# A change to a kernel

A Trainium2 kernel in raw Bass. Each change is traced through the code before it is run; then its result is given, and at the end why.

## The inputs

From the reference program:

~~~python
kernel_name = 'mk_seq_preln_d2_jaxref_r8_1d0784'
~~~

The reference program's inputs, by name, type and shape:

~~~text
L0_attn_x: float32 [2, 1024, 128]
L0_attn_Wq: float32 [128, 128]
L0_attn_Wk: float32 [128, 128]
L0_attn_Wv: float32 [128, 128]
L0_attn_Wo: float32 [128, 128]
L0_attn_W_gamma: float32 [16]
L0_attn_b_gamma: float32 [16]
L0_attn_W_lambda: float32 [16]
L0_attn_b_lambda: float32 [16]
L0_ffn_router_w: float32 [16, 128]
L0_ffn_bias: float32 [16]
L0_ffn_gate_w: float32 [16, 128, 128]
L0_ffn_up_w: float32 [16, 128, 128]
L0_ffn_down_w: float32 [16, 128, 128]
L0_ffn_sh_gate_w: float32 [128, 256]
L0_ffn_sh_up_w: float32 [128, 256]
L0_ffn_sh_down_w: float32 [256, 128]
L1_attn_A: float32 [128, 128]
L1_attn_B: float32 [128, 128]
L1_attn_C: float32 [128, 128]
L1_attn_gamma: float32 [128]
L1_attn_beta: float32 [128]
L1_ffn_q_w: float32 [128, 128]
L1_ffn_q_b: float32 [128]
L1_ffn_k_w: float32 [128, 64]
L1_ffn_k_b: float32 [64]
L1_ffn_v_w: float32 [128, 64]
L1_ffn_v_b: float32 [64]
L1_ffn_o_w: float32 [128, 128]
L1_ffn_o_b: float32 [128]
L1_ffn_router_w: float32 [128, 8]
L1_ffn_router_b: float32 [8]
L1_ffn_w1: float32 [8, 128, 256]
L1_ffn_b1: float32 [8, 256]
L1_ffn_w2: float32 [8, 256, 128]
L1_ffn_b2: float32 [8, 128]
~~~

## The kernel

This version passes the check below. Parts that the changes do not touch are left out, as marked.

~~~python
from contextlib import ExitStack
import concourse.bass as bass
from concourse import mybir
F32 = mybir.dt.float32
I32 = mybir.dt.int32
F16 = mybir.dt.float16
BF16 = mybir.dt.bfloat16
ALU = mybir.AluOpType
ACT = mybir.ActivationFunctionType
AX = mybir.AxisListType.X
B, T, D = 2, 1024, 128
P = 128
NT = B * T // P
TB = T // P
CH = 512
NC = B * T // CH
H1, DK = 16, 8
E0, NG, TKG, K0, NSH = 16, 4, 2, 4, 2
WR = 4
SEG = 256
SEGS = T // SEG
H3, KPH = 16, 4
LAT = H3 * KPH
E1, TOPK = 8, 2
HG = 4
NHG = H3 // HG
# ... lines 27 to 32 stand in the diff
    def __call__(self, ins):
        self.n += 1
        ins.then_inc(self.sem, 1)
        self.eng.wait_ge(self.sem, self.base + self.n)
        return ins
def rsqrt(nc, link, y, x, t):
    link(nc.vector.tensor_scalar(y.bitcast(I32), x.bitcast(I32), 1, None, ALU.logical_shift_right))
    link(nc.vector.tensor_scalar(y.bitcast(I32), y.bitcast(I32), -1.0, RSQRT_SEED, ALU.mult, ALU.add))
    for _ in range(3):
        link(nc.vector.tensor_tensor(t, y, y, ALU.mult))
        link(nc.vector.scalar_tensor_tensor(out=t, in0=x, scalar=-0.5, in1=t, op0=ALU.mult, op1=ALU.mult))
        link(nc.vector.scalar_tensor_tensor(out=y, in0=t, scalar=1.5, in1=y, op0=ALU.add, op1=ALU.mult))
def ln_moments(nc, link, stats, small):
    mean, rstd, dif, cv = (small[:, k, :] for k in range(4))
    nc.vector.tensor_tensor(dif, stats[:, :, 1], stats[:, :, 4], ALU.subtract)
    nc.vector.tensor_tensor(mean, stats[:, :, 1], stats[:, :, 4], ALU.add)
    link(nc.vector.tensor_tensor(cv, stats[:, :, 2], stats[:, :, 5], ALU.add))
    nc.vector.tensor_scalar(mean, mean, 0.5, None, ALU.mult)
    nc.vector.tensor_scalar(cv, cv, 1.0 / D, LN_EPS, ALU.mult, ALU.add)
    link(nc.vector.tensor_tensor(dif, dif, dif, ALU.mult))
    link(nc.vector.scalar_tensor_tensor(out=cv, in0=dif, scalar=0.25, in1=cv, op0=ALU.mult, op1=ALU.add))
    rsqrt(nc, link, rstd, cv, dif)
def layer_norm(nc, link, dst, src, stats, small, done, n=NT):
    for i in range(n):
        ins = nc.vector.bn_stats(stats[:, i, :], src[:, i, :])
    link(ins)
    ln_moments(nc, link, stats, small)
    for i in range(n):
        nc.vector.tensor_scalar(dst[:, i, :], src[:, i, :], small[:, 0, i:i + 1], small[:, 1, i:i + 1],
                                ALU.subtract, ALU.mult).then_inc(done, 1)
def seg_tiles(c):
    n = SEG // P
    return [b * TB + c * n + q for b in range(B) for q in range(n)]
def build(nc, a, out, stage):
    ctx = ExitStack()
    with ctx:
        def sb(name, shape, dt=F32):
            return ctx.enter_context(nc.sbuf_tensor(name, shape, dt))
        def sem(name):
            return ctx.enter_context(nc.semaphore(name))
        banks = ctx.enter_context(nc.psum_tensor("banks", [P, 8, 512], F32))
        ps = [banks[:, i, :] for i in range(8)]
        m = {
            "x": sb("x", [P, NT, D]), "xn": sb("xn", [P, NT, D]), "xT": sb("xT", [P, B * T]),
            "stats": sb("stats", [P, NT, 6]), "small": sb("small", [P, 4, NT]),
            "ident": sb("ident", [P, P]), "banks": banks,
        }
        g = {"ld_x": [sem(f"ld_x{i}") for i in range(NC)], "ld_id": sem("ld_id")}
        with ExitStack() as own:
            gated_recurrence(nc, own, a, m, g, ps)
        with ExitStack() as both:
            m["wt"] = both.enter_context(nc.sbuf_tensor("wt", [P, WR, 3, D], F32))
            m["comb"] = both.enter_context(nc.sbuf_tensor("comb", [P, NT, E0], F32))
            if stage >= 2:
                with ExitStack() as own:
                    grouped_experts(nc, own, a, m, g, ps)
            if stage >= 3:
                with ExitStack() as own:
                    gelu_recurrence(nc, own, a, m, g, ps)
        if stage >= 4:
            with ExitStack() as own:
                attention_experts(nc, own, a, m, g, ps)
        stored = sem("stored")
        with nc.Block() as block:
            @block.sync
            def _(sp):
                o = out.rearrange("b (i p) d -> p (b i) d", p=P)
                for c in range(NC):
                    sp.dma_start(o[:, 4 * c:4 * c + 4, :], m["x"][:, 4 * c:4 * c + 4, :]).then_inc(stored, 16)
                sp.wait_ge(stored, 16 * NC)
def scoped(nc, own):
    def sb(name, shape, dt=F32):
        return own.enter_context(nc.sbuf_tensor(name, shape, dt))
    def sem(name):
        return own.enter_context(nc.semaphore(name))
    return sb, sem
def gated_recurrence(nc, own, a, m, g, ps):
    sb, sem = scoped(nc, own)
    x, xn, xT, stats, small, ident = (m[k] for k in ("x", "xn", "xT", "stats", "small", "ident"))
    wT = sb("wT", [P, 3, D])
    wk_rep = sb("wk_rep", [P, DK, P])
    wo_rep = sb("wo_rep", [P, DK, D])
    par = sb("par", [P, 4, H1])
    qT = sb("qT", [P, B * T])
# ... lines 117 to 125 left out
    S = sb("S", [P, 2, T])
    qS = sb("qS", [P, 2, T])
    ld_w, ld_p, ld_o = sem("a_ld_w"), sem("a_ld_p"), sem("a_ld_o")
# ... lines 129 to 137 left out
    with nc.Block() as block:
        @block.sync
        def _(sp):
            xin = a["x"].rearrange("b (i p) d -> p (b i) d", p=P)
            for c in range(NC):
                sp.dma_start(x[:, 4 * c:4 * c + 4, :], xin[:, 4 * c:4 * c + 4, :]).then_inc(g["ld_x"][c], 16)
            for k, name in enumerate(("W_gamma", "b_gamma", "W_lambda", "b_lambda")):
                src = a[name].rearrange("(o h) -> o h", o=1)
                sp.dma_start(par[:, k, :], src.broadcast_to([P, H1])).then_inc(ld_p, 16)
        @block.scalar
        def _(act):
            act.dma_start(ident[:], a["ident"]).then_inc(g["ld_id"], 16)
            for k, name in enumerate(("WkT", "WqT", "WvT")):
                act.dma_start(wT[:, (1, 0, 2)[k], :], a[name]).then_inc(ld_w, 16)
# ... lines 152 to 154 left out
            for c in range(NC):
                act.wait_ge(xT_ps, 4 * c + 4)
                nc.scalar.copy(xT[:, CH * c:CH * c + CH], ps[c][:]).then_inc(xT_done, 1)
# ... lines 158 to 161 left out
            for c in range(NC):
                for k, dst in enumerate((qT, vT)):
                    act.wait_ge(proj, 2 * c + k + 1)
                    nc.scalar.copy(dst[:, CH * c:CH * c + CH], ps[4 + (2 * c + k) % 4][:]).then_inc(proj_out, 1)
# ... lines 166 to 169 left out
            nc.scalar.copy(rho_x[:].rearrange("p i (h v) -> p (i h) v", v=DK), spread(gat[:, 2])).then_inc(rho_spread, 1)
            for c in range(NC):
                act.wait_ge(exp_ps, 2 * c + 1)
                nc.scalar.copy(rhoE[:, CH * c:CH * c + CH], ps[2 * (c % 2)][:]).then_inc(rho_out, 1)
        @block.gpsimd
        def _(pool):
            pool.wait_ge(ld_w, 48)
            for j in range(DK):
                src = wT[:, 1, j::DK].rearrange("p (h o) -> p h o", o=1).broadcast_to([P, H1, DK])
                nc.gpsimd.tensor_copy(wk_rep[:, j, :].rearrange("p (h v) -> p h v", v=DK), src).then_inc(rep, 1)
# ... lines 180 to 190 left out
        def _(pe):
            pe.wait_ge(g["ld_id"], 16)
            for i in range(NT):
                pe.wait_ge(xn_done, i + 1)
                nc.tensor.transpose(ps[i // 4][:, P * (i % 4):P * (i % 4) + P], xn[:, i, :], ident[:]).then_inc(xT_ps, 1)
            pe.wait_ge(ld_w, 48)
# ... lines 197 to 208 left out
            for c in range(NC):
# ... lines 210 to 215 left out
                for k in range(2):
                    for i in range(4):
                        mm = nc.tensor.transpose(ps[2 * (c % 2) + k][:, P * i:P * i + P],
                                                 (rho_x, g_x)[k][:, 4 * c + i, :], ident[:])
                    mm.then_inc(exp_ps, 1)
# ... lines 221 to 225 left out
            def key_column(n):
                if n >= 2:
                    pe.wait_ge(w_done, n - 1)
                for h in range(2):
                    c = T * (n // DK) + CH * h
                    mm = nc.tensor.matmul(ps[2 * (n % 2) + h][:], wk_rep[:, n % DK, :], xT[:, c:c + CH],
                                          start=True, stop=True)
                mm.then_inc(k_ps, 1)
            key_column(0)
            for n in range(B * DK):
# ... lines 236 to 239 left out
                for i in range(TB):
                    mm = nc.tensor.matmul(ps[4 + 2 * b + i // 4][:, P * (i % 4):P * (i % 4) + P],
                                          qS[:, n % 2, P * i:P * i + P], wo_rep[:, j, :],
                                          start=(j == 0 and i % 4 == 0), stop=(j == DK - 1), skip_group_check=True)
                mm.then_inc(o_ps, 1)
        @block.vector
        def _(ve):
# ... lines 247 to 250 left out
            for c in range(NC):
# ... lines 252 to 254 left out
                nc.vector.tensor_reduce(s2[:, 4 * c:4 * c + 4, :],
                                        ksq[:, 4 * c:4 * c + 4, :].rearrange("p i (h j) -> p i h j", j=DK),
                                        AX, ALU.add).then_inc(s_done, 1)
# ... lines 258 to 266 left out
            for k in range(2):
                link(nc.vector.tensor_tensor(gat[:, k], s1[:], bc(2 * k), ALU.mult))
                ins = nc.vector.tensor_tensor(gat[:, k], gat[:, k], bc(2 * k + 1), ALU.add)
                if k == 0:
                    link(ins)
            ins.then_inc(z_done, 1)
# ... lines 273 to 286 left out
            for n in range(B * DK):
                b = n // DK
                ve.wait_ge(k_ps, n + 1)
                for h in range(2):
                    ins = nc.vector.tensor_tensor(w[:, n % 2, CH * h:CH * h + CH],
                                                  uT[:, T * b + CH * h:T * b + CH * h + CH],
                                                  ps[2 * (n % 2) + h][:], ALU.mult)
                ins.then_inc(w_done, 1)
# ... lines 295 to 297 left out
                nc.vector.tensor_tensor_scan(S[:, n % 2, :], rhoE[:, T * b:T * b + T], w[:, n % 2, :], 0.0,
                                             ALU.mult, ALU.add).then_inc(S_done, 1)
            for b in range(B):
                ve.wait_ge(o_ps, DK * (b + 1))
                for h in range(2):
                    i = TB * b + 4 * h
                    xs = x[:, i:i + 4, :].rearrange("p i d -> p (i d)")
                    nc.vector.tensor_tensor(xs, xs, ps[4 + 2 * b + h][:], ALU.add)
def turn_tiles(nc, eng, ps, src, ident, ready, turned, first=0):
    for i in range(first, first + NT):
        eng.wait_ge(ready, i + 1)
        nc.tensor.transpose(ps[i // 4][:, P * (i % 4):P * (i % 4) + P], src[:, i, :], ident[:]).then_inc(turned, 1)
def grouped_experts(nc, own, a, m, g, ps):
    sb, sem = scoped(nc, own)
    x, xn, xT, stats, small, ident = (m[k] for k in ("x", "xn", "xT", "stats", "small", "ident"))
    wt, comb = m["wt"], m["comb"]
    wsh = sb("b_wsh", [P, NSH, 3, D])
    rw = sb("b_rw", [P, E0])
# ... lines 316 to 323 left out
    tot = sb("b_tot", [P, NT])
    th = sb("b_th", [P, 2, CH])
    act_ = sb("b_act", [P, 2, CH])
    ld_c, ld_s, ld_w = sem("b_ld_c"), sem("b_ld_s"), [sem(f"b_ld_w{j}") for j in range(WR)]
    dve, xn_done, xT_ps, xT_done = sem("b_dve"), sem("b_xn"), sem("b_xT_ps"), sem("b_xT")
    logit, esig = sem("b_logit"), sem("b_esig")
    h_ps, u_ps, th_done, hu_done, y_ps, acc_done = (sem("b_" + n) for n in ("h", "u", "th", "hu", "y", "acc"))
    gtmp = sem("b_gtmp")
    SHARED = NSH * NC
    first = xT[:].rearrange("p (b t) -> p b t", b=B)[:, :, 0:SEG]
    with nc.Block() as block:
        @block.sync
        def _(sp):
            sp.dma_start(rw[:], a["router0"]).then_inc(ld_c, 16)
            sp.dma_start(bias[:], a["bias0"].rearrange("(o e) -> o e", o=1).broadcast_to([P, E0])).then_inc(ld_c, 16)
            sp.dma_start(low_e[:].rearrange("p i j -> p (i j)"),
                         a["low_e"].rearrange("(o e) -> o e", o=1).broadcast_to([P, E0 * E0])).then_inc(ld_c, 16)
            sp.dma_start(low_g[:].rearrange("p i j -> p (i j)"),
                         a["low_g"].rearrange("(o e) -> o e", o=1).broadcast_to([P, NG * NG])).then_inc(ld_c, 16)
            for k in range(NSH):
                sp.dma_start(wsh[:, k].rearrange("p m c -> p (m c)"), a["moe0"][E0 + k]).then_inc(ld_s, 16)
            w = a["moe0"][0:E0].rearrange("(f k) r c -> k f r c", k=WR)
            for j in range(WR):
                sp.dma_start(wt[:, j].rearrange("p m c -> p (m c)"), w[j, 0]).then_inc(ld_w[j], 16)
            with nc.sync.Fori(1, E0 // WR) as f:
                for j in range(WR):
                    sp.wait_ge(y_ps, f * WR + (SHARED - WR + j + 1))
                    sp.dma_start(wt[:, j].rearrange("p m c -> p (m c)"),
                                 w[j, bass.ds(f, 1)].rearrange("o r c -> r (o c)")).then_inc(ld_w[j], 16)
        @block.scalar
        def _(act):
            for c in range(NC):
                act.wait_ge(xT_ps, 4 * c + 4)
                nc.scalar.copy(xT[:, CH * c:CH * c + CH], ps[c][:]).then_inc(xT_done, 1)
# ... lines 358 to 361 left out
            def half_tanh(n, k):
                act.wait_ge(h_ps, n + 1)
# ... lines 364 to 369 left out
        def _(pe):
            turn_tiles(nc, pe, ps, xn, ident, xn_done, xT_ps)
            pe.wait_ge(ld_c, 64)
            pe.wait_ge(xT_done, NC)
            for i in range(NT):
                mm = nc.tensor.matmul(ps[4][:, E0 * i:E0 * i + E0], xT[:, P * i:P * i + P], rw[:], start=True, stop=True)
            mm.then_inc(logit, 1)
            pe.wait_ge(esig, 1)
            def up(n, k, w, cols):
                pe.wait_ge(hu_done, n + 1)
                nc.tensor.matmul(ps[k][:], w[:, 0, :], cols, start=True, stop=True).then_inc(h_ps, 1)
                nc.tensor.matmul(ps[2 + k][:], w[:, 1, :], cols, start=True, stop=True).then_inc(u_ps, 1)
            def down(n, k, w):
                pe.wait_ge(hu_done, n + 3)
                pe.wait_ge(acc_done, n + 1)
                for i in range(4):
                    mm = nc.tensor.matmul(ps[4 + k][:, P * i:P * i + P], act_[:, k, P * i:P * i + P],
                                          w[:, 2, :], start=True, stop=True)
                mm.then_inc(y_ps, 1)
# ... lines 389 to 394 left out
            pe.wait_ge(ld_w[0], 16)
            up(SHARED, 0, wt[:, 0], first)
            down(SHARED - 1, 1, wsh[:, NSH - 1])
            with nc.tensor.Fori(0, E0 // WR - 1) as f:
                for j in range(WR):
                    nxt = (j + 1) % WR
                    pe.wait_ge(ld_w[nxt], f * 16 + (16 if j + 1 < WR else 32))
                    up(f * WR + (SHARED + j + 1), (j + 1) % 2, wt[:, nxt], first)
                    down(f * WR + (SHARED + j), j % 2, wt[:, j])
            for j in range(WR):
                n = SHARED + E0 - WR + j
                if j + 1 < WR:
                    pe.wait_ge(ld_w[j + 1], 16 * (E0 // WR))
# ... lines 408 to 410 left out
        def _(ve):
            link = Chain(ve, dve)
            nc.vector.memset(tot[:], 0.0).then_inc(hu_done, 2)
            nc.vector.memset(rk[:], 0.0).then_inc(acc_done, 2)
# ... lines 415 to 446 left out
            def silu(n, k):
                ve.wait_ge(th_done, n + 1)
                nc.vector.scalar_tensor_tensor(out=act_[:, k, :], in0=th[:, k, :], scalar=1.0, in1=ps[k][:],
                                               op0=ALU.add, op1=ALU.mult).then_inc(gtmp, 1)
# ... lines 451 to 453 left out
            def accumulate(n, k, tiles, weight):
                ve.wait_ge(y_ps, n + 1)
                ve.wait_ge(acc_done, n + 2)
                for q, i in enumerate(tiles):
                    ins = nc.vector.scalar_tensor_tensor(out=x[:, i, :], in0=ps[4 + k][:, P * q:P * q + P],
                                                         scalar=weight(i), in1=x[:, i, :], op0=ALU.mult, op1=ALU.add)
                ins.then_inc(acc_done, 1)
            def shared(n):
                accumulate(n, n % 2, range(4 * (n % NC), 4 * (n % NC) + 4), lambda i: 0.5)
            def expert(n, k, e):
                accumulate(n, k, seg_tiles(0), lambda i: comb[:, i, bass.ds(e, 1)])
# ... lines 465 to 477 left out
def ranks(nc, link, out, val, scratch, low, n):
# ... lines 479 to 481 left out
    own = val.rearrange("p t (i o) -> p t i o", o=1).broadcast_to([P, NT, n, n])
# ... lines 483 to 488 left out
def gelu_recurrence(nc, own, a, m, g, ps):
    sb, sem = scoped(nc, own)
    x, xn, xT, stats, small, ident = (m[k] for k in ("x", "xn", "xT", "stats", "small", "ident"))
    wt, comb = m["wt"], m["comb"]
# ... lines 493 to 496 left out
    GATE, TANH, UP, GATED, HIDDEN, DOWN, ADD = 0, 2, 4, 3, 7, 10, 12
# ... lines 498 to 513 left out
    ld_a, ld_w = sem("c_lda"), [sem(f"c_ld_w{j}") for j in range(WR)]
# ... lines 515 to 519 left out
    y_ps, nrm = sem("c_y"), sem("c_nrm")
# ... lines 521 to 527 left out
    with nc.Block() as block:
        @block.sync
        def _(sp):
            for k, name in enumerate(("AT", "BT", "CT")):
                sp.dma_start(wABC[:, k, :], a[name]).then_inc(ld_a, 16)
            for k, name in enumerate(("gamma", "beta")):
                sp.dma_start(gb[:, k, :], a[name].rearrange("(o e) -> o e", o=1).broadcast_to([P, D])).then_inc(ld_a, 16)
            w = a["moe0"][0:E0].rearrange("(f k) r c -> k f r c", k=WR)
            with nc.sync.Fori(0, SEGS - 1) as c:
                with nc.sync.Fori(0, E0 // WR) as f:
                    for j in range(WR):
                        sp.wait_ge(down_ps, c * (4 * E0) + f * (4 * WR) + 4 * (j + 1))
                        sp.dma_start(wt[:, j].rearrange("p m c -> p (m c)"),
                                     w[j, bass.ds(f, 1)].rearrange("o r c -> r (o c)")).then_inc(ld_w[j], 16)
        @block.scalar
        def _(act):
            nc.scalar.preload_act_table(ACT.Gelu)
            def chunk(c, beside):
                act.wait_ge(nxT_ps, c + 1)
                nc.scalar.copy(nxT[:].rearrange("p b t -> p (b t)"), ps[0][:]).then_inc(nxT_done, 1)
# ... lines 548 to 584 left out
        def _(pe):
# ... lines 586 to 591 left out
            def beside_step(s, c, r, tiles):
                j, w = s // SLOT, s % SLOT
                before = tiles + 4 * j
                if GATE <= w < GATE + 4 or UP <= w < UP + 4:
                    up = w >= UP
                    i = w % 4
                    if w == GATE:
                        pe.wait_ge(ld_w[j], c * (16 * (E0 // WR)) + r * 16 + 16)
# ... lines 600 to 602 left out
                    nc.tensor.matmul(ps[2 * up + i // 2][:, P * (i % 2):P * (i % 2) + P], wt[:, j, int(up), :],
                                     xT[:, bass.ds(t, P)], start=True, stop=True).then_inc(up_ps if up else gate_ps, 1)
# ... lines 605 to 609 left out
            def chunk(c, beside):
                for i in range(4):
                    pe.wait_ge(nx_done, c * 4 + (i + 1))
                    mm = nc.tensor.transpose(ps[0][:, P * i:P * i + P], nx[:, i, :], ident[:])
                mm.then_inc(nxT_ps, 1)
# ... lines 615 to 634 left out
            pe.wait_ge(kept, T // HALF + 2)
            for i in range(NT):
                hp = hall[:].rearrange("p b t -> p (b t)")[:, P * i:P * i + P]
                nc.tensor.matmul(ps[i // 4][:, P * (i % 4):P * (i % 4) + P], hp, wABC[:, 2, :],
                                 start=True, stop=True).then_inc(y_ps, 1)
        @block.vector
        def _(ve):
# ... lines 642 to 647 left out
            def norm(n, link, tiles):
                for i in range(4):
                    ins = nc.vector.bn_stats(stats4[:, i, :], tiles[i])
                link(ins)
# ... lines 652 to 664 left out
            def beside_step(s, c, r, tiles):
                j, w = s // SLOT, s % SLOT
                before = tiles + 4 * j
                if GATED <= w < GATED + 4:
                    i = w - GATED
                    ve.wait_ge(th_done, before + (2 * (i // 2) + 2))
                    nc.vector.scalar_tensor_tensor(out=hid[:, i, :], in0=th[:, i, :], scalar=1.0,
                                                   in1=ps[i // 2][:, P * (i % 2):P * (i % 2) + P],
                                                   op0=ALU.add, op1=ALU.mult).then_inc(gated, 1)
                elif HIDDEN <= w < HIDDEN + 4:
# ... lines 675 to 679 left out
                elif ADD <= w < ADD + 4:
# ... lines 681 to 684 left out
                    nc.vector.scalar_tensor_tensor(out=xc[:, i, :], in0=ps[i // 2][:, P * (i % 2):P * (i % 2) + P],
                                                   scalar=cc[:, i, bass.ds(r * WR + j, 1)], in1=xc[:, i, :],
                                                   op0=ALU.mult, op1=ALU.add).then_inc(added, 1)
            def chunk(c, beside):
                with nc.vector.Fori(0, ROUNDS) as r:
                    steps = c * SEG + r * RING
                    tiles = c * (4 * E0) + r * (4 * WR)
                    for s in range(RING):
                        ve.wait_ge(hf_done, steps + (s + 1))
                        nc.vector.tensor_tensor(h2[:, s, :], hf[:, s, :], h1[:, s, :], ALU.subtract).then_inc(h2_done, 1)
                        if beside:
                            beside_step(s, c, r, tiles)
                if beside:
# ... lines 698 to 701 left out
            ve.wait_ge(xc_in, 3 * (SEGS - 1))
            for i in range(NT):
                ve.wait_ge(y_ps, i + 1 if i % 4 else i + 4)
                ins = nc.vector.bn_stats(stats[:, i, :], ps[i // 4][:, P * (i % 4):P * (i % 4) + P])
            link(ins)
            ln_moments(nc, link, stats, small)
            for i in range(NT):
                ins = nc.vector.tensor_scalar(xn[:, i, :], ps[i // 4][:, P * (i % 4):P * (i % 4) + P],
                                              small[:, 0, i:i + 1], small[:, 1, i:i + 1], ALU.subtract, ALU.mult)
            link(ins)
            whole = lambda k: gb[:, k, :].rearrange("p (o e) -> p o e", o=1).broadcast_to([P, NT, D])
            link(nc.vector.tensor_tensor(xn[:], xn[:], whole(0), ALU.mult))
            link(nc.vector.tensor_tensor(xn[:], xn[:], whole(1), ALU.add))
# ... lines 715 to 724 stand in the diff
GROUPS = B * NHG
UNITS = HG * TB
AHEAD = 8
PIECES = 4
PIECE = T // PIECES
NM = 1 + 2 * PARTS
TURN_AT = 6
MAX_AT = UNITS - 2
READ = 2 * PIECES
def selections():
    import numpy as np
    sel = np.zeros((2, H3, KPH, NHG, 2, PARTS, HG, 32), np.float32)
    for h in range(H3):
        for t, parts in enumerate(TERMS):
            for side in range(2):
# ... lines 740 to 749 stand in the diff
    col = sb("d_col", [P, 3 + HG])
    vb = sb("d_vb", [P, LAT])
    sel = sb("d_sel", [P, NHG, 2, PARTS, P], BF16)
    idb = sb("d_idb", [P, P], BF16)
    qk = sb("d_qk", [P, B * T])
    part = sb("d_part", [P, PARTS, B * T], BF16)
    vall = sb("d_vall", [P, GROUPS, TB, HG, KPH])
    vs = sb("d_vs", [P, 2, TB, HG, 32])
    rows = sb("d_rows", [P, 2, GROUPS, T], BF16)
    km = sb("d_km", [P, 2, HG, T], BF16)
    qh = sb("d_qh", [P, 2, HG, T], BF16)
    qm = sb("d_qm", [P, 2, T], BF16)
    mx = sb("d_mx", [P, 2, TB, HG])
# ... lines 763 to 765 left out
    ex = sb("d_ex", [P, NE, T])
    ot = sb("d_ot", [P, T])
    rs = sb("d_rs", [P, TB, HG])
    ao = sb("d_ao", [P, NT, LAT])
    aoT = xT[0:LAT]
    ld_c, dve, xn_done, xT_ps, xT_done = (sem("d_" + n) for n in ("ldc", "dve", "xn", "xT_ps", "xT"))
    qk_ps, qk_done, split, v_ps, v_done, hs_in = (sem("d_" + n) for n in ("qk_ps", "qk", "split", "v_ps", "v", "hs"))
    r_ps, r_out, km_done, qh_done, vs_done = (sem("d_" + n) for n in ("r_ps", "r_out", "km", "qh", "vs"))
    s_ps, s_max, qm_ps, qm_out = (sem("d_" + n) for n in ("s_ps", "smax", "qm_ps", "qm_out"))
    e_ps, e_done, pv, ot_done, ot_ps, ao_done = (sem("d_" + n) for n in ("e_ps", "e", "pv", "ot", "ot_ps", "ao"))
    aoT_ps, aoT_done, mla_ps, fin = (sem("d_" + n) for n in ("aoT_ps", "aoT", "mla_ps", "fin"))
    ready, mdve, rs_done = sem("d_ready"), sem("d_mdve"), sem("d_rs")
    aov = ao[:].rearrange("p (b s) (g c) -> p b g s c", b=B, g=NHG)
# ... lines 779 to 785 stand in the diff
        with engine.Fori(1, GROUPS // 2 - 1) as f:
            for k in range(2):
                body(f * 2 + k, k, True, 2)
        body(GROUPS - 2, 0, True, 1)
        body(GROUPS - 1, 1, True, 0)
    with nc.Block() as block:
        @block.sync
        def _(sp):
            sp.dma_start(wqk[:], a["wqk"]).then_inc(ld_c, 16)
            sp.dma_start(wv[:], a["wv1"]).then_inc(ld_c, 16)
            sp.dma_start(wo[:], a["wo1"]).then_inc(ld_c, 16)
            sp.dma_start(col[:, 0:1], a["bqk"].rearrange("(p o) -> p o", o=1)).then_inc(ld_c, 16)
            sp.dma_start(col[:, 1:2], a["ob1"].rearrange("(p o) -> p o", o=1)).then_inc(ld_c, 16)
            sp.dma_start(col[:, 2:3 + HG], a["rows"]).then_inc(ld_c, 16)
# ... lines 800 to 805 stand in the diff
            for c in range(NC):
                act.wait_ge(xT_ps, 4 * c + 4)
                nc.scalar.copy(xT[:, CH * c:CH * c + CH], ps[c][:]).then_inc(xT_done, 1)
            act.wait_ge(ld_c, LOADS)
            for c in range(NC):
                act.wait_ge(qk_ps, c + 1)
                nc.scalar.activation(qk[:, CH * c:CH * c + CH], ps[4 + c][:], ACT.Identity, bias=col[:, 0:1]).then_inc(qk_done, 1)
            nc.scalar.preload_act_table(ACT.Exp)
            for i, (n, side, h) in enumerate(SPREADS):
                act.wait_ge(r_ps, i + 1)
                dst = rows[:, side, n, CH * h:CH * h + CH]
                if side:
                    nc.scalar.activation(dst, bank_of(i)[:], ACT.Identity, bias=col[:, 2:3]).then_inc(r_out, 1)
                else:
                    nc.scalar.copy(dst, bank_of(i)[:]).then_inc(r_out, 1)
            def q_rows(n, k, h):
                act.wait_ge(qm_ps, n * 2 + (h + 1))
                nc.scalar.copy(qm[:, k, CH * h:CH * h + CH], ps[h][:]).then_inc(qm_out, 1)
            def take_outputs(n, h):
                act.wait_ge(pv, n * (TB * PIECES) + (READ + (TB - 1) * PIECES + 2 * (h + 1)))
                nc.scalar.copy(ot[:, CH * h:CH * h + CH], ps[6 + h][:]).then_inc(ot_done, 1)
            def group(n, k, before, after):
                for u in range(UNITS):
                    if after and u >= MAX_AT:
# ... lines 830 to 833 left out
                    nc.scalar.activation(ex[:, u % NE, :], banks[:, 2 + 2 * (u % 2):4 + 2 * (u % 2), :].rearrange("p k c -> p (k c)"),
                                         ACT.Exp, scale=0.5).then_inc(e_done, 1)
                    if before and u in (2, 3):
                        if before is not FIRST:
# ... lines 838 to 844 left out
            for c in range(NC):
                act.wait_ge(aoT_ps, 4 * c + 4)
                nc.scalar.copy(aoT[:, CH * c:CH * c + CH], ps[c][0:LAT, :]).then_inc(aoT_done, 1)
            for c in range(NC):
                act.wait_ge(mla_ps, c + 1)
                nc.scalar.activation(mla[:, CH * c:CH * c + CH], ps[4 + c][:], ACT.Identity, bias=col[:, 1:2]).then_inc(fin, 1)
        @block.gpsimd
        def _(pool):
# ... lines 853 to 855 left out
            nc.gpsimd.tensor_tensor(x[:], x[:], xn[:], ALU.add).then_inc(hs_in, 1)
            def one_head_rows(dst, side, n, done):
                for hh in range(HG):
                    src = rows[:, side, bass.ds(n, 1), :].rearrange("p o t -> p (o t)")
                    nc.gpsimd.tensor_tensor(dst[:, hh, :], src, col[:, 3 + hh:4 + hh].broadcast_to([P, T]), ALU.mult).then_inc(done, 1)
            def values_of(n, k):
                src = vall[:, bass.ds(n, 1)].rearrange("p o s h k -> p (o s) h k")
                nc.gpsimd.tensor_copy(vs[:, k, :, :, 0:KPH], src).then_inc(vs_done, 1)
            pool.wait_ge(ld_c, LOADS)
# ... lines 865 to 868 left out
            pool.wait_ge(v_done, B)
# ... lines 870 to 880 left out
            with nc.gpsimd.Fori(0, GROUPS // 2 - 1) as f:
# ... lines 882 to 885 left out
        def _(pe):
            turn_tiles(nc, pe, ps, xn, ident, xn_done, xT_ps)
            pe.wait_ge(ld_c, LOADS)
            for c in range(NC):
                pe.wait_ge(xT_done, c + 1)
                nc.tensor.matmul(ps[4 + c][:], wqk[:], xT[:, CH * c:CH * c + CH], start=True, stop=True).then_inc(qk_ps, 1)
# ... lines 892 to 895 left out
            def spread(i):
# ... lines 897 to 900 left out
                for k in range(PARTS):
                    if i < 4:
                        pe.wait_ge(split, PARTS * (c // CH) + k + 1)
                    mm = nc.tensor.matmul(bank_of(i)[:], sel[:, n % NHG, side, k, :], part[:, k, c:c + CH],
                                          start=(k == 0), stop=(k == PARTS - 1))
                mm.then_inc(r_ps, 1)
# ... lines 907 to 922 left out
            def q_and_max(n, h, seen):
# ... lines 924 to 927 left out
                for i in range(4):
                    mm = nc.tensor.matmul(ps[h][:, P * i:P * i + P], mrow[:, 4 * h + i].rearrange("p h c -> p (h c)"), idb[:],
                                          start=False, stop=True, skip_group_check=True)
                mm.then_inc(qm_ps, 1)
            def weights(n, k, u, before):
# ... lines 933 to 935 left out
                for h in range(2):
                    mm = nc.tensor.matmul(ps[2 + 2 * (u % 2) + h][:], km[:, k, hh, P * tt:P * tt + P],
                                          qm[:, k, CH * h:CH * h + CH], start=True, stop=True)
                mm.then_inc(e_ps, 1)
            def values(n, k, v):
# ... lines 941 to 944 left out
                for hh in range(HG):
                    mm = nc.tensor.matmul(ps[6 + c // CH][32 * hh:32 * hh + 32, c % CH:c % CH + PIECE], vs[:, k, tt, hh, :],
# ... lines 947 to 949 left out
                mm.then_inc(pv, 1)
# ... lines 951 to 960 left out
            def turn_outputs(n, h, seen):
                pe.wait_ge(ot_done, n * 2 + (h + 1))
                pe.wait_ge(s_max, seen)
                for i in range(TB // 2):
                    mm = nc.tensor.transpose(ps[h][:, P * i:P * i + P], ot[:, CH * h + P * i:CH * h + P * i + P], ident[:])
                mm.then_inc(ot_ps, 1)
            def group(n, k, before, after):
                for u in range(UNITS):
# ... lines 969 to 978 left out
                    at = u - (TURN_AT if turns else MAX_AT)
# ... lines 980 to 993 left out
                    if turns:
                        pe.wait_ge(ao_done, n * 2 + (at - 1))
                    else:
                        pe.wait_ge(qm_out, n * 2 + (3 + at))
# ... lines 998 to 1001 left out
            pe.wait_ge(v_done, B)
# ... lines 1003 to 1023 left out
            for i in range(NT):
                nc.tensor.transpose(ps[i // 4][0:LAT, P * (i % 4):P * (i % 4) + P], ao[:, i, :], ident[:]).then_inc(aoT_ps, 1)
            for c in range(NC):
                pe.wait_ge(aoT_done, c + 1)
                nc.tensor.matmul(ps[4 + c][:], wo[:], aoT[:, CH * c:CH * c + CH], start=True, stop=True).then_inc(mla_ps, 1)
        @block.vector
        def _(ve):
# ... lines 1031 to 1033 left out
            for c in range(NC):
                ve.wait_ge(qk_done, c + 1)
                at = slice(CH * c, CH * c + CH)
                for k in range(PARTS):
                    nc.vector.tensor_copy(part[:, k, at], qk[:, at]).then_inc(split, 1)
                    if k < PARTS - 1:
                        ve.wait_ge(split, PARTS * c + k + 1)
                        link(nc.vector.tensor_tensor(qk[:, at], qk[:, at], part[:, k, at], ALU.subtract))
                if c == 0:
                    ve.wait_ge(ld_c, LOADS)
                    for b in range(B):
                        ve.wait_ge(v_ps, NT)
                        nc.vector.tensor_tensor(vall[:, NHG * b:NHG * b + NHG].rearrange("p g s h k -> p s g (h k)"),
                                                ps[b][:].rearrange("p (s g e) -> p s g e", s=TB, g=NHG),
                                                vb[:].rearrange("p (o g e) -> p o g e", o=1, g=NHG).broadcast_to([P, TB, NHG, HG * KPH]),
                                                ALU.add).then_inc(v_done, 1)
# ... lines 1050 to 1057 left out
            def maximum_beside(n, u, after, h, place):
                if u + AHEAD < UNITS:
                    if after >= 1:
                        maximum(n + 1, u + AHEAD, h, place)
                elif after >= 2:
                    maximum(n + 2, u + AHEAD - UNITS, h, place)
            def maxima_to_rows(n, step):
                part_of = lambda p: mrow[:, :, :, MAX_ROW + p]
                if step == 0:
                    ve.wait_ge(s_max, n * (2 * UNITS) + 2 * UNITS)
                    ins = nc.vector.tensor_tensor(mtop[:], mx[:, 0], mx[:, 1], ALU.max)
                else:
                    ve.wait_ge(mdve, n * NM + step)
                    if step == 1:
                        ins = nc.vector.tensor_scalar(mtop[:], mtop[:], -1.0, None, ALU.mult)
                    elif step % 2 == 0:
                        ins = nc.vector.tensor_copy(part_of(step // 2 - 1), mtop[:])
                    else:
                        ins = nc.vector.tensor_tensor(mtop[:], mtop[:], part_of(step // 2 - 1), ALU.subtract)
                ins.then_inc(mdve, 1)
                if step == 0:
                    ve.wait_ge(mdve, n * NM + 1)
            def outputs(n, h):
# ... lines 1081 to 1085 left out
                dst = aov[:, bass.ds(n // NHG, 1), bass.ds(n % NHG, 1), 4 * h:4 * h + 4, :]
                nc.vector.tensor_tensor(dst.rearrange("p a c s (q k) -> p (a c s) q k", q=HG), o[:, :, :, 0:KPH],
                                        r.rearrange("p s (q o) -> p s q o", o=1).broadcast_to([P, 4, HG, KPH]),
                                        ALU.mult).then_inc(ao_done, 1)
            def group(n, k, before, after):
                for u in range(UNITS):
                    if after and 0 <= u + AHEAD - UNITS < NM:
                        maxima_to_rows(n + 1, u + AHEAD - UNITS)
                    swapped = (before and u == TURN_AT) or (after and u == MAX_AT)
                    for place, h in enumerate((1, 0) if swapped else (0, 1)):
                        if before and place == 1 and TURN_AT <= u < TURN_AT + 2:
                            outputs(n - 1, u - TURN_AT)
                        maximum_beside(n, u, after, h, place)
            ve.wait_ge(ready, 1)
            for u in range(UNITS):
                for h in range(2):
                    maximum(0, u, h, h)
            for step in range(NM):
                maxima_to_rows(0, step)
            for u in range(AHEAD):
                for h in range(2):
                    maximum(1, u, h, h)
# ... lines 1108 to 1145 stand in the diff
                    sp.dma_start(wt[:, k].rearrange("p m c -> p (m c)"),
                                 w[k, bass.ds(f, 1)].rearrange("o r c -> r (o c)")).then_inc(ld_w[k], 16)
        @block.scalar
        def _(act):
# ... lines 1150 to 1220 stand in the diff
            link(nc.vector.tensor_tensor(pr[:], ps[6][:, 0:NT * E1].rearrange("p (i e) -> p i e", e=E1),
                                         rb[:].rearrange("p (o e) -> p o e", o=1).broadcast_to([P, NT, E1]), ALU.add))
            link(nc.vector.tensor_reduce(tot[:], pr[:], AX, ALU.max))
            nc.vector.tensor_tensor(pr[:], pr[:], wide(tot[:], E1), ALU.subtract).then_inc(arg, 1)
            ve.wait_ge(ex_done, 1)
            link(nc.vector.tensor_reduce(tot[:], pr[:], AX, ALU.add))
            link(nc.vector.reciprocal(tot[:], tot[:]))
            link(nc.vector.tensor_tensor(pr[:], pr[:], wide(tot[:], E1), ALU.mult))
            ranks(nc, link, rk[:], pr[:], rank, low, E1)
            link(nc.vector.tensor_scalar(flat(rk[:]), flat(rk[:]), float(TOPK), None, ALU.is_lt))
            link(nc.vector.tensor_tensor(pr[:], pr[:], rk[:], ALU.mult))
            link(nc.vector.tensor_reduce(tot[:], pr[:], AX, ALU.add))
            link(nc.vector.tensor_scalar(tot[:], tot[:], 1e-8, None, ALU.add))
# ... lines 1234 to 1253 stand in the diff
    import concourse.bacc as bacc
    from concourse import mybir as mb
    from concourse.bass_utils import run_bass_kernel_spmd
    i = {k: np.asarray(v) for k, v in inputs.items()}
    arrays = {
        "x": i["L0_attn_x"],
        "WqT": i["L0_attn_Wq"].T, "WkT": i["L0_attn_Wk"].T, "WvT": i["L0_attn_Wv"].T, "WoT": i["L0_attn_Wo"].T,
        "W_gamma": i["L0_attn_W_gamma"], "b_gamma": i["L0_attn_b_gamma"],
        "W_lambda": i["L0_attn_W_lambda"], "b_lambda": i["L0_attn_b_lambda"],
        "ident": np.eye(128, dtype=np.float32),
        "AT": i["L1_attn_A"].T, "BT": i["L1_attn_B"].T, "CT": i["L1_attn_C"].T,
        "gamma": i["L1_attn_gamma"], "beta": i["L1_attn_beta"],
        "wqk": np.concatenate([i["L1_ffn_q_w"].reshape(128, 16, 8)[:, :, :4].reshape(128, 64), i["L1_ffn_k_w"]], axis=1),
# ... lines 1267 to 1271 left out
        "moe1": np.concatenate([i["L1_ffn_w1"], i["L1_ffn_w2"].reshape(8, 2, 128, 128).transpose(0, 2, 1, 3).reshape(8, 128, 256)], axis=2),
        "b1T": i["L1_ffn_b1"].reshape(16, 128).T, "b2": i["L1_ffn_b2"],
        "router1": i["L1_ffn_router_w"], "rb1": i["L1_ffn_router_b"],
        "low_1": np.tri(8, k=-1, dtype=np.float32).reshape(-1),
        "router0": i["L0_ffn_router_w"].T, "bias0": i["L0_ffn_bias"],
# ... lines 1277 to 1290 left out
~~~

## The check

Each version is built for the chip and then run in the instruction-level simulator with its race detector on. The run must end, and the outputs must be finite and agree with the reference within bounds. A version can fail by a data race, a semaphore race, a deadlock, NaN or inf, wrong values, a read of memory that it has not written, or a refusal by the build. The simulator fills memory that was never written with NaN and refuses most reads of bytes that still belong to an earlier tile.

## Change 1, to the kernel above

~~~diff
--- before.py
+++ after.py
@@ -27,6 +27,7 @@
 LN_EPS = 1e-5
 ZSCALE = 64.0
 RSQRT_SEED = float(0x5F3759DF)
+FIRST = "first"
 class Chain:
     def __init__(self, eng, sem, base=0):
         self.eng, self.sem, self.base, self.n = eng, sem, base, 0
@@ -715,10 +716,19 @@
             link(nc.vector.tensor_tensor(x[:], x[:], xn[:], ALU.add))
 def attention_experts(nc, own, a, m, g, ps):
     sb, sem = scoped(nc, own)
-    mla = sb("d_mla", [P, B * T])
+    e = {
+        "mla": sb("d_mla", [P, B * T]),
+        "wt": sb("e_wt", [P, 2, 4, D]),
+        "b1": sb("e_b1", [P, 2 * E1]),
+        "b2": sb("e_b2", [E1, D]),
+        "rw": sb("e_rw", [P, E1]),
+        "rb": sb("e_rb", [P, E1]),
+        "low": sb("e_low", [P, E1, E1]),
+        "ld_c": sem("e_ld_c"), "ld_w": [sem("e_ld_w0"), sem("e_ld_w1")],
+    }
     with ExitStack() as inner:
-        attention(nc, inner, a, m, g, ps, mla)
-    gelu_experts(nc, own, a, m, g, ps, mla)
+        attention(nc, inner, a, m, g, ps, e)
+    gelu_experts(nc, own, a, m, g, ps, e)
 PARTS = 3
 TERMS = ((0, 0), (0, 1), (1, 0), (1, 1), (0, 2), (2, 0))
 MAX_ROW = len(TERMS) * KPH
@@ -740,10 +750,10 @@
                 for k in range(KPH):
                     sel[side, h, k, h // HG, side, parts[side], h % HG, t * KPH + k] = 1
     return sel.reshape(P, NHG * 2 * PARTS * P)
-def attention(nc, own, a, m, g, ps, mla):
+def attention(nc, own, a, m, g, ps, e):
     sb, sem = scoped(nc, own)
     x, xn, xT, stats, small, ident = (m[k] for k in ("x", "xn", "xT", "stats", "small", "ident"))
-    banks = m["banks"]
+    banks, mla = m["banks"], e["mla"]
     wqk = sb("d_wqk", [P, P])
     wv = sb("d_wv", [P, LAT])
     wo = sb("d_wo", [LAT, D])
@@ -779,7 +789,6 @@
     SPREADS = [(n, side, h) for n in range(GROUPS) for side in (1, 0) for h in range(2)]
     def bank_of(i):
         return ps[2 + i % 6]
-    FIRST = "first"
     def groups(engine, body):
         body(0, 0, False, 2)
         body(1, 1, FIRST, 2)
@@ -800,6 +809,14 @@
             sp.dma_start(vb[:], a["vb1"].rearrange("(o e) -> o e", o=1).broadcast_to([P, LAT])).then_inc(ld_c, 16)
             sp.dma_start(sel[:].rearrange("p g s k c -> p (g s k c)"), a["sel"]).then_inc(ld_c, 16)
             sp.dma_start(idb[:], a["identb"]).then_inc(ld_c, 16)
+            w = a["moe1"].rearrange("(f k) r c -> k f r c", k=2)
+            for k in range(2):
+                sp.dma_start(e["wt"][:, k].rearrange("p m c -> p (m c)"), w[k, 0]).then_inc(e["ld_w"][k], 16)
+            for dst, src in ((e["rw"][:], a["router1"]), (e["b1"][:], a["b1T"]), (e["b2"][:], a["b2"]),
+                             (e["rb"][:], a["rb1"].rearrange("(o e) -> o e", o=1).broadcast_to([P, E1])),
+                             (e["low"][:].rearrange("p i j -> p (i j)"),
+                              a["low_1"].rearrange("(o e) -> o e", o=1).broadcast_to([P, E1 * E1]))):
+                sp.dma_start(dst, src).then_inc(e["ld_c"], 16)
         LOADS = 16 * 9
         @block.scalar
         def _(act):
@@ -1108,38 +1125,26 @@
             groups(nc.vector, group)
             for h in range(2):
                 outputs(GROUPS - 1, h)
-def gelu_experts(nc, own, a, m, g, ps, mla):
+def gelu_experts(nc, own, a, m, g, ps, e):
     sb, sem = scoped(nc, own)
     x, ident = m["x"], m["ident"]
-    wt = sb("e_wt", [P, 2, 4, D])
-    b1 = sb("e_b1", [P, 2 * E1])
+    mla, wt, b1, b2, rw, rb, low = (e[k] for k in ("mla", "wt", "b1", "b2", "rw", "rb", "low"))
+    ld_c, ld_w = e["ld_c"], e["ld_w"]
     b1e = sb("e_b1e", [P, 2, 2])
-    b2 = sb("e_b2", [E1, D])
-    rw = sb("e_rw", [P, E1])
-    rb = sb("e_rb", [P, E1])
-    low = sb("e_low", [P, E1, E1])
     rank = sb("e_rank", [P, 2, NT, E1 * E1])
     rk = sb("e_rk", [P, NT, E1])
     pr = sb("e_pr", [P, NT, E1])
     tot = sb("e_tot", [P, NT])
     combT = sb("e_combT", [E1, B * T])
     act_ = sb("e_act", [P, 2, 2, CH])
-    ld_c, ld_w = sem("e_ld_c"), [sem("e_ld_w0"), sem("e_ld_w1")]
     b_cur = sem("e_b_cur")
     dve, logit, arg, ex_done, comb_done = (sem("e_" + n) for n in ("dve", "logit", "arg", "ex", "comb"))
-    cT_ps, cT_done, b_ps, h_ps, act_done, y_ps, acc_done = (sem("e_" + n) for n in
-                                                           ("cT_ps", "cT", "b_ps", "h", "act", "y", "acc"))
+    cT_ps, cT_done, b_ps, b_in, h_ps, act_done, y_ps, acc_done = (
+        sem("e_" + n) for n in ("cT_ps", "cT", "b_ps", "b_in", "h", "act", "y", "acc"))
     with nc.Block() as block:
         @block.sync
         def _(sp):
             w = a["moe1"].rearrange("(f k) r c -> k f r c", k=2)
-            for k in range(2):
-                sp.dma_start(wt[:, k].rearrange("p m c -> p (m c)"), w[k, 0]).then_inc(ld_w[k], 16)
-            for dst, src in ((rw[:], a["router1"]), (b1[:], a["b1T"]), (b2[:], a["b2"]),
-                             (rb[:], a["rb1"].rearrange("(o e) -> o e", o=1).broadcast_to([P, E1])),
-                             (low[:].rearrange("p i j -> p (i j)"),
-                              a["low_1"].rearrange("(o e) -> o e", o=1).broadcast_to([P, E1 * E1]))):
-                sp.dma_start(dst, src).then_inc(ld_c, 16)
             with nc.sync.Fori(1, E1 // 2) as f:
                 for k in range(2):
                     sp.wait_ge(y_ps, f * (2 * NC) + ((k - 1) * NC + 2))
@@ -1150,71 +1155,90 @@
             act.wait_ge(arg, 1)
             nc.scalar.activation(pr[:].rearrange("p i e -> p (i e)"), pr[:].rearrange("p i e -> p (i e)"),
                                  ACT.Exp).then_inc(ex_done, 1)
-            for c in range(NC):
-                act.wait_ge(cT_ps, 4 * c + 4)
-                nc.scalar.copy(combT[:, CH * c:CH * c + CH], ps[4 + c % 2][0:E1, :]).then_inc(cT_done, 1)
             nc.scalar.preload_act_table(ACT.Gelu)
-            with nc.scalar.Fori(0, E1 // 2) as f:
-              for k in range(2):
-                e = f * 2 + k
-                nc.scalar.copy(b1e[:, k], b1[:, bass.ds(e * 2, 2)]).then_inc(b_cur, 1)
-                act.wait_ge(b_cur, e + 1)
+            def weights_out(c):
+                act.wait_ge(cT_ps, c + 1)
+                nc.scalar.copy(combT[:, CH * c:CH * c + CH], ps[6 + c % 2][0:E1, :]).then_inc(cT_done, 1)
+            def expert(n, k, last=False):
+                nc.scalar.copy(b1e[:, k], b1[:, bass.ds(n * 2, 2)]).then_inc(b_cur, 1)
+                act.wait_ge(b_cur, n + 1)
                 for c in range(NC):
-                    act.wait_ge(y_ps, e * NC + (c + 1))
+                    act.wait_ge(y_ps, n * NC + (c + 1))
                     for h in range(2):
-                        act.wait_ge(h_ps, e * (2 * NC) + (2 * c + h + 1))
+                        act.wait_ge(h_ps, n * (2 * NC) + (2 * c + h + 1))
                         nc.scalar.activation(act_[:, c % 2, h, :], ps[2 * (c % 2) + h][:], ACT.Gelu,
                                              bias=b1e[:, k, h:h + 1]).then_inc(act_done, 1)
+                    if last and c:
+                        weights_out(c - 1)
+                if last:
+                    weights_out(NC - 1)
+            with nc.scalar.Fori(0, E1 // 2 - 1) as f:
+                for k in range(2):
+                    expert(f * 2 + k, k)
+            expert(E1 - 2, 0, last=True)
+            expert(E1 - 1, 1)
         @block.tensor
         def _(pe):
             pe.wait_ge(ld_c, 80)
             for i in range(NT):
                 mm = nc.tensor.matmul(ps[6][:, E1 * i:E1 * i + E1], mla[:, P * i:P * i + P], rw[:], start=True, stop=True)
             mm.then_inc(logit, 1)
-            pe.wait_ge(comb_done, 1)
-            for i in range(NT):
-                c = i // 4
-                if i % 4 == 0 and c >= 2:
-                    pe.wait_ge(cT_done, c - 1)
-                nc.tensor.transpose(ps[4 + c % 2][0:E1, P * (i % 4):P * (i % 4) + P], pr[:, i, :], ident[:]).then_inc(cT_ps, 1)
-            pe.wait_ge(cT_done, NC)
-            for i in range(NT):
-                c = i // 4
-                mm = nc.tensor.matmul(ps[c][:, P * (i % 4):P * (i % 4) + P], combT[:, P * i:P * i + P], b2[:],
-                                      start=True, stop=True)
-            mm.then_inc(b_ps, 1)
-            pe.wait_ge(acc_done, 2)
-            def up(k, e, c):
-                if k or c >= 2:
-                    pe.wait_ge(act_done, e * (2 * NC) + 2 * (c - 1))
+            def up(n, k, c):
+                if not (n is FIRST and c < 2):
+                    pe.wait_ge(act_done, (0 if n is FIRST else n) * (2 * NC) + 2 * (c - 1))
                 for h in range(2):
                     nc.tensor.matmul(ps[2 * (c % 2) + h][:], wt[:, k, h, :], mla[:, CH * c:CH * c + CH],
                                      start=True, stop=True).then_inc(h_ps, 1)
-            def down(k, e, c):
-                pe.wait_ge(act_done, e * (2 * NC) + (2 * c + 2))
-                pe.wait_ge(acc_done, e * NC + (c + 1))
+            def down(n, k, c):
+                pe.wait_ge(act_done, n * (2 * NC) + (2 * c + 2))
+                pe.wait_ge(acc_done, n * NC + (c + 1))
                 for i in range(4):
                     for h in range(2):
                         mm = nc.tensor.matmul(ps[4 + c % 2][:, P * i:P * i + P], act_[:, c % 2, h, P * i:P * i + P],
                                               wt[:, k, 2 + h, :], start=(h == 0), stop=(h == 1))
                 mm.then_inc(y_ps, 1)
-            with nc.tensor.Fori(0, E1 // 2) as f:
-                for k in range(2):
-                    e = f * 2 + k
-                    pe.wait_ge(ld_w[k], f * 16 + 16)
-                    up(k, e, 0)
-                    up(k, e, 1)
-                    down(k, e, 0)
-                    up(k, e, 2)
-                    down(k, e, 1)
-                    up(k, e, 3)
-                    down(k, e, 2)
-                    down(k, e, 3)
+            def turn_weights(c):
+                if c >= 2:
+                    pe.wait_ge(cT_done, c - 1)
+                for i in range(4):
+                    mm = nc.tensor.transpose(ps[6 + c % 2][0:E1, P * i:P * i + P], pr[:, 4 * c + i, :], ident[:])
+                mm.then_inc(cT_ps, 1)
+            def b2_product(c):
+                pe.wait_ge(cT_done, min(c + 3, NC))
+                if c >= 2:
+                    pe.wait_ge(b_in, c - 1)
+                for i in range(4):
+                    at = CH * c + P * i
+                    mm = nc.tensor.matmul(ps[6 + c % 2][:, P * i:P * i + P], combT[:, at:at + P], b2[:], start=True, stop=True)
+                mm.then_inc(b_ps, 1)
+            def expert(n, k, after, beside=None):
+                down(n, k, 0)
+                for c in range(1, NC + 1):
+                    if c + 1 < NC:
+                        up(n, k, c + 1)
+                    elif after is not None:
+                        if c + 1 == NC:
+                            pe.wait_ge(ld_w[1 - k], after)
+                        up(n + 1, 1 - k, c + 1 - NC)
+                    if c < NC:
+                        down(n, k, c)
+                    if beside:
+                        beside(c - 1)
+            pe.wait_ge(ld_w[0], 16)
+            up(FIRST, 0, 0)
+            up(FIRST, 0, 1)
+            with nc.tensor.Fori(0, E1 // 2 - 1) as f:
+                expert(f * 2, 0, f * 16 + 16)
+                expert(f * 2 + 1, 1, f * 16 + 32)
+            pe.wait_ge(comb_done, 1)
+            expert(E1 - 2, 0, 16 * (E1 // 2), turn_weights)
+            expert(E1 - 1, 1, None, b2_product)
         @block.vector
         def _(ve):
             link = Chain(ve, dve)
             flat = lambda t: t.rearrange("p i e -> p (i e)")
             nc.vector.memset(rk[:], 0.0).then_inc(y_ps, 2)
+            nc.vector.memset(tot[:], 0.0).then_inc(acc_done, 2)
             wide = lambda t, n: t.rearrange("p (i o) -> p i o", o=1).broadcast_to([P, NT, n])
             ve.wait_ge(ld_c, 80)
             ve.wait_ge(logit, 1)
@@ -1234,20 +1258,23 @@
             link(nc.vector.reciprocal(tot[:], tot[:]))
             link(nc.vector.tensor_scalar(tot[:], tot[:], 0.3, None, ALU.mult))
             nc.vector.tensor_tensor(pr[:], pr[:], wide(tot[:], E1), ALU.mult).then_inc(comb_done, 1)
-            ve.wait_ge(b_ps, 1)
-            for c in range(NC):
-                xs = x[:, 4 * c:4 * c + 4, :].rearrange("p i d -> p (i d)")
-                ins = nc.vector.tensor_tensor(xs, xs, ps[c][:], ALU.add)
-            ins.then_inc(acc_done, 2)
-            ve.wait_ge(acc_done, 2)
-            with nc.vector.Fori(0, E1) as e:
+            ve.wait_ge(comb_done, 1)
+            def expert(n, last=False):
                 for c in range(NC):
-                    ve.wait_ge(y_ps, e * NC + (c + 3))
+                    ve.wait_ge(y_ps, n * NC + (c + 3))
                     for i in range(4 * c, 4 * c + 4):
                         ins = nc.vector.scalar_tensor_tensor(out=x[:, i, :], in0=ps[4 + c % 2][:, P * (i % 4):P * (i % 4) + P],
-                                                             scalar=pr[:, i, bass.ds(e, 1)], in1=x[:, i, :],
+                                                             scalar=pr[:, i, bass.ds(n, 1)], in1=x[:, i, :],
                                                              op0=ALU.mult, op1=ALU.add)
                     ins.then_inc(acc_done, 1)
+                    if last:
+                        ve.wait_ge(b_ps, c + 1)
+                        ve.wait_ge(acc_done, NC * E1 - NC + c + 3)
+                        xs = x[:, 4 * c:4 * c + 4, :].rearrange("p i d -> p (i d)")
+                        nc.vector.tensor_tensor(xs, xs, ps[6 + c % 2][:], ALU.add).then_inc(b_in, 1)
+            with nc.vector.Fori(0, E1 - 1) as n:
+                expert(n)
+            expert(E1 - 1, last=True)
 _STAGE = 4
 def kernel(**inputs):
     import numpy as np
~~~

### Trace

1. The diff, hunk by hunk.
   - `FIRST` becomes a module name.
   - `attention_experts` builds a dict `e` holding `mla`, `e_wt`, `e_b1`, `e_b2`, `e_rw`, `e_rb`, `e_low` and the semaphores `ld_c`, `ld_w[0..1]`. These are now live during attention.
   - `attention` takes `e`, and its sync queue gains seven loads.
   - `gelu_experts` loses those loads and adds `b_in`.
   - ACT: the combT copies move into expert 6, reading banks 6/7.
   - PE: `up` runs one expert ahead, transposes sit beside expert 6, and b2 products sit beside expert 7 in banks 6/7.
   - DVE: `tot` memset gives `acc_done` 2, a `comb_done` wait is added, and the b2 add moves to the end of each chunk of expert 7.

2. Space and names. Extra bytes per partition during attention are 4096 + 64 + 512 + 32 + 32 + 256 = 4992. Printed residents sum to about 149 KiB (`rows` 32768, `km` and `qh` 16384 each, `part` 12288, and so on), apart from `ex` at NE × 4096 and lines 763 to 765. NE is in a left-out line, so the total cannot be formed. The Trainium skill's SBUF page gives about 208 KiB usable, so nothing printed points at an overflow. `before is not FIRST` now resolves to the module string, which is the same object that `groups` passes.

3. Do the moved loads still precede their readers? Five loads raise `e["ld_c"]` to 80. PE and DVE both still have `wait_ge(ld_c, 80)`. ACT reads `b1` only after `arg`, which DVE raises after that wait. `wt[:, 0]` is read after `pe.wait_ge(ld_w[0], 16)`. The semaphores belong to `own`, which outlives both blocks, and the loads may cross the block end safely because the waits demand the full count.

4. Weights in the loop. In trip f, `expert(f * 2, 0, f * 16 + 16)` waits for `ld_w[1]`: 16, 32, 48 for experts 1, 3, 5. `expert(f * 2 + 1, 1, f * 16 + 32)` waits for `ld_w[0]`: 32, 48, 64 for experts 2, 4, 6. Expert 6 waits for `ld_w[1]` at 64. Each slot gets four loads, so 64 is reached. Sync reloads slot 0 at `y_ps` 8f - 2; with the initial 2, that is 8f - 4 downs, exactly the end of expert 2f - 2. Slot 1 waits 8f + 2, the end of expert 2f - 1. The early `up(n + 1)` reads the other slot, after its own wait. No overwrite is possible here.

5. Can `up` overwrite a bank that ACT still reads? With G = 4n + c, bank pair c % 2 needs chunk G - 2 finished, so `act_done` 2(G - 1). The code waits n*8 + 2(c - 1). For (0,2) that is 2, for (1,0) it is 6, for (7,1) it is 56. All match. Only the two `FIRST` calls skip it, on banks nobody in the block has used.

6. Does running ahead deadlock? For expert n the PE order is down 0, up 2, down 1, up 3, down 2, up(n+1,0), down 3, up(n+1,1). `up(n+1,0)` needs ACT at (n,2), which needs `y_ps` 4n+3, meaning 4n+1 downs: down 0 is already issued. Down 3 needs ACT at (n,3), which needs 4n+2 downs, and `acc_done` 4n+4, which is 2 plus 4n+2 accumulates, up to (n,1). Both exist. ACT at (n+1,0) needs 4n+3 downs, satisfied by down 2.

7. Two engines increment `y_ps`: DVE by 2 at the memset, PE by 1 per down. The removed `comb_done` wait used to order them. Is the first PE increment still behind the memset? `down(0,0,0)` waits `act_done` 2; ACT raised that only after `wait_ge(y_ps, 1)`, which only the memset can meet. PE's increment is therefore always second. `acc_done` comes from DVE alone, so its first two waits are met by the `tot` memset.

8. The early start beside routing. PE issues logits to bank 6 first, then experts use banks 0 to 5. DVE reads bank 6 undisturbed, and PE touches it again only after `pe.wait_ge(comb_done, 1)`. PE can run only as far as `acc_done` 2 before routing finishes, and DVE's routing depends on nothing later than `logit` and `ex_done`. Bank 6 carries no conflict.

9. Turning weights, expert 6. Turn 0 follows down 1, turn 1 follows down 2, turn 2 follows down 3, turn 3 follows up(7,1). ACT's `weights_out(0)` comes after chunk 1, which down 1 needs; `weights_out(1)` after chunk 2; `weights_out(2)` and `(3)` after chunk 3. Turn 2 waits `cT_done` 1 and turn 3 waits 2, each guarding its bank. ACT never waits for a turn that sits behind ACT work still to come.

10. b2 products, expert 7. Product 0 waits `cT_done` 3, so turned chunk 2 has left bank 6; product 1 waits 4, so chunk 3 has left bank 7. Products 2 and 3 wait `b_in` 1 and 2. Each 128-column product is a single matmul with `start=True`. By the Trainium skill's PSUM page, a start clears bits and not data, so the neighbours in the bank survive. Operands `combT` and `b2` span 8 partitions each; the output is 128 by 128.

11. Could DVE and PE lock in expert 7? DVE chunk 0 accumulates, raises `acc_done` to 31, then waits `b_ps` 1; PE reaches product 0 after down 1, which needs `acc_done` 30, from (6,3). Down 2 needs 31, raised before DVE's `b_ps` wait. Down 3 needs 32, from chunk 1, reachable once product 0 is done. Product 3 needs `b_in` 2, reachable after product 1. `NC * E1 - NC + c + 3` is 31, 32, 33, 34, equal to 2 + 28 + c + 1.

12. Read after write on DVE. The final add reads `xs` behind that `acc_done` wait. Between experts, `y_ps` for (n+1,c) follows PE's wait on `acc_done` 4n + c + 5, covering (n,c). `pr` as a scalar is covered by the added `ve.wait_ge(comb_done, 1)`. The VectorE page warns that same-engine reads can be stale without a semaphore, and each such read here has one. `memset(tot)` is only overwritten later, by the routing reduces, before any read of it.

13. Values. Expert contributions use `pr` after the 0.3 scaling, and the b2 term uses the transpose of the same `pr`. The change only moves the bias addition from first to last. Eight experts run on every engine: DVE 7 + 1, ACT and PE 6 + 2.

14. Weighing it: the riskiest new access is PE's first `y_ps` increment without the old `comb_done` gate, closed by `act.wait_ge(y_ps, n * NC + (c + 1))` ahead of `act_done`. Next is the reuse of banks 6/7, closed by `pe.wait_ge(cT_done, min(c + 3, NC))` and `b_in`. No fault follows from the printed lines, and the forecast is a pass, with the unformed space total as the remaining doubt.

Verdict before the run: it passes the check (chance of passing: 90 in 100).

### Result

The version passed the check.

## Why change 1 passed

A near version failed with a data race:

~~~text
RaceCondition: Single-core race (core 0)
READ(e_pr) without proper synchronization with prior op WRITE(e_pr) which is DVE instruction #2827, but this READ is only synchronized with DVE instructions through #2826.
Prior Instruction I-10491 : DVE TensorTensor wait:S[e_dve]>=15 out=[dt.float32@e_pr_set:[[128, 128], [1, 128]]] in=[dt.float32@e_pr_set:[[128, 128], [1, 128]], dt.float32@e_tot_set:[[16, 128], [1, 16], [0, 8]]] op=AluOpType.mult  update:S[e_comb]++1
[cut]
~~~

From that version to this one:

~~~diff
--- before.py
+++ after.py
@@ -1157,4 +1157,7 @@
                                  ACT.Exp).then_inc(ex_done, 1)
             nc.scalar.preload_act_table(ACT.Gelu)
+            def weights_out(c):
+                act.wait_ge(cT_ps, c + 1)
+                nc.scalar.copy(combT[:, CH * c:CH * c + CH], ps[6 + c % 2][0:E1, :]).then_inc(cT_done, 1)
             def expert(n, k, last=False):
                 nc.scalar.copy(b1e[:, k], b1[:, bass.ds(n * 2, 2)]).then_inc(b_cur, 1)
@@ -1166,7 +1169,8 @@
                         nc.scalar.activation(act_[:, c % 2, h, :], ps[2 * (c % 2) + h][:], ACT.Gelu,
                                              bias=b1e[:, k, h:h + 1]).then_inc(act_done, 1)
-                    if last:
-                        act.wait_ge(cT_ps, c + 1)
-                        nc.scalar.copy(combT[:, CH * c:CH * c + CH], ps[6 + c % 2][0:E1, :]).then_inc(cT_done, 1)
+                    if last and c:
+                        weights_out(c - 1)
+                if last:
+                    weights_out(NC - 1)
             with nc.scalar.Fori(0, E1 // 2 - 1) as f:
                 for k in range(2):
@@ -1255,4 +1259,5 @@
             link(nc.vector.tensor_scalar(tot[:], tot[:], 0.3, None, ALU.mult))
             nc.vector.tensor_tensor(pr[:], pr[:], wide(tot[:], E1), ALU.mult).then_inc(comb_done, 1)
+            ve.wait_ge(comb_done, 1)
             def expert(n, last=False):
                 for c in range(NC):
~~~

The easiest place to break was the DVE queue just after routing. The last routing op writes `pr` and raises `comb_done`; the next DVE work reads `pr[:, i, bass.ds(n, 1)]` as a per-partition scalar.

Before the change, DVE first passed `ve.wait_ge(b_ps, 1)`. PE raised `b_ps` only after its own `pe.wait_ge(comb_done, 1)`, so that removed wait carried the order back to DVE. Now PE waits on `comb_done` only before expert 6. Expert 0 on DVE waits only for `y_ps` 3, which the memset's 2 and PE's first `down` supply without `comb_done`. The added `ve.wait_ge(comb_done, 1)` restores the order.

The near version lacks that line. It also differs on ACT: there each chunk of expert 6 waits for `cT_ps` before the next chunk's Gelu, while turn 0 sits behind `down` 1, which needs chunk 1's Gelu. By the printed code that is a separate deadlock, which the message does not report. Its message names the writer, the DVE multiply into `e_pr` that updates `S[e_comb]++1`, as DVE instruction #2827, with the read synchronized only through #2826. The reader is not named in the printed part; it is likely the first `scalar_tensor_tensor` of expert 0 on DVE.

The deciding rule comes from the message and from the Trainium skill's VectorE page: queue order and the DRAIN do not make a same-engine read-after-write safe, and a scalar operand can be read stale. The effect of the near version on a chip was not run.

The trace in hindsight. The forecast was right. Step 12 decided it: it closed the scalar read of `pr` with "the added `ve.wait_ge(comb_done, 1)`", the line whose absence the near run reports, though step 14 ranked the first `y_ps` increment as riskiest. Recounted: 4992 bytes, slot loads up to 64, `act_done` 2, 6 and 56, and `acc_done` 31 to 34. Step 9's order also holds: `weights_out(0)` follows chunk 1, which `down` 1 needs before turn 0. Step 2 rested partly on left-out lines, NE among them; the pass settles that the build found space. It also settles, for the simulator only, the doubts about deadlock and reuse of banks 6 and 7.

To carry over. When a change removes or moves a wait that carried a Vector result's completion through another engine, check that the Vector engine still has a wait that covers the producer, directly or through another engine, or an explicit drain, before its own next read of it, above all for a per-partition scalar.
